# A change to a kernel

A Trainium2 kernel in raw Bass. Each change is traced through the code before it is run; then its result is given, and at the end why.

## The inputs

From the reference program:

~~~python
kernel_name = 'mk_early_fusion_d4_tok_img1024_r4_9e746f'
~~~

The reference program's inputs, by name, type and shape:

~~~text
x: float32 [16, 3, 96, 96]
txt: float32 [16, 77, 256]
L0_tok_W1: float32 [768, 256]
L0_tok_b1: float32 [256]
L0_tok_W2: float32 [256, 256]
L0_tok_b2: float32 [256]
L0_attn_W_dt: float32 [256, 256]
L0_attn_b_dt: float32 [256]
L0_attn_W_B: float32 [16, 256]
L0_attn_W_C: float32 [16, 256]
L0_attn_D_param: float32 [256]
L0_attn_A_log: float32 [256, 16]
L0_attn_gamma: float32 [256]
L0_attn_beta: float32 [256]
L0_ffn_gate_w: float32 [15, 256]
L0_ffn_fc1_w: float32 [15, 512, 256]
L0_ffn_fc1_b: float32 [15, 512]
L0_ffn_geglu_mult: float32 [15, 256]
L0_ffn_fc2_w: float32 [15, 256, 256]
L0_ffn_fc2_b: float32 [15, 256]
L0_ffn_s_fc1_w: float32 [1024, 256]
L0_ffn_s_fc1_b: float32 [1024]
L0_ffn_s_geglu_mult: float32 [512]
L0_ffn_s_fc2_w: float32 [256, 512]
L0_ffn_s_fc2_b: float32 [256]
L1_attn_W_f: float32 [768, 256]
L1_attn_b_f: float32 [768]
L1_attn_W_down: float32 [256, 384]
L1_ffn_W_fc: float32 [1024, 256]
L1_ffn_ln_w: float32 [1024]
L1_ffn_ln_b: float32 [1024]
L1_ffn_W_proj: float32 [256, 1024]
L2_attn_W_theta: float32 [64, 256]
L2_attn_W_phi: float32 [64, 256]
L2_attn_W_g: float32 [256, 256]
L2_ffn_w_gate: float32 [1024, 256]
L2_ffn_w_up: float32 [1024, 256]
L2_ffn_w_down: float32 [256, 1024]
L3_attn_params: float32 [16, 136]
L3_attn_Wv: float32 [256, 256]
L3_attn_bv: float32 [256]
L3_attn_Wo: float32 [256, 256]
L3_attn_bo: float32 [256]
L3_ffn_w_router: float32 [256, 8]
L3_ffn_w1: float32 [8, 256, 1024]
L3_ffn_b1: float32 [8, 1024]
L3_ffn_w2: float32 [8, 1024, 256]
L3_ffn_b2: float32 [8, 256]
~~~

## The kernel

This version passes the check below. Parts that the changes do not touch are left out, as marked.

~~~python
import numpy as np
import concourse.bass as bass
from concourse import mybir
from contextlib import ExitStack
F32 = mybir.dt.float32
F16 = mybir.dt.float16
I32 = mybir.dt.int32
U32 = mybir.dt.uint32
ALU = mybir.AluOpType
ACT = mybir.ActivationFunctionType
AX = mybir.AxisListType
NB = 16
L = 113
LP = 36
D = 256
KC = D // 128
GB = 4
NG = NB // GB
GT = GB * L
# ... lines 20 to 22 left out
def wait_alone(eng, core, sem, value):
    if not isinstance(value, int):
        value = eng.to_reg(value)
    eng.wait_ge(core.gate, 1)
    eng.wait_ge(sem, value)
class Chain:
    def __init__(self, eng, sem, base=0):
        self.eng, self.sem, self.base, self.n = eng, sem, base, 0
    def step(self, ins):
        ins.then_inc(self.sem, 1)
        self.n += 1
        self.eng.wait_ge(self.sem, self.base + self.n)
class Stage:
# ... lines 36 to 40 left out
    def sb(self, name, shape, dt=F32):
        return self.ctx.enter_context(self.nc.sbuf_tensor(f"{self.name}_{name}", shape, dt))
    def ps(self, name, shape, dt=F32):
        return self.ctx.enter_context(self.nc.psum_tensor(f"{self.name}_{name}", shape, dt))
# ... lines 45 to 58 left out
def split_weights(st, core, loads, again=()):
# ... lines 60 to 71 left out
    def on_scalar(act):
        for (name, dram, hi, lo), buf, landed in zip(loads, bufs, sems):
            act.wait_ge(landed, 16)
            act.activation(hi, buf[:], ACT.Copy, scale=WS).then_inc(hi_done, 1)
# ... lines 76 to 84 left out
def stage_constants(nc, core):
    with Stage(nc, "const") as st:
        zeroed, made, cast = st.sem("zeroed"), st.sem("made"), st.sem("cast")
        with nc.Block() as block:
            @block.gpsimd
            def _(pool):
                pool.memset(core.ident[:, :], 0.0).then_inc(zeroed, 1)
                pool.wait_ge(zeroed, 1)
                pool.affine_select(out=core.ident[:, :], in_=core.ident[:, :], compare_op=ALU.not_equal, fill=1.0,
# ... lines 94 to 98 left out
                pool.tensor_copy(core.ident16[:, :], core.ident[:, :]).then_inc(cast, 1)
                pool.sem_inc(core.gate, 1)
                pool.wait_ge(cast, 1)
def stage_tokens(nc, core, d, m):
# ... lines 103 to 105 left out
    with Stage(nc, "tok") as st:
# ... lines 107 to 113 left out
        hid = [st.ps(f"hid{j}", [128, 512]) for j in range(2)]
        emb = [st.ps(f"emb{j}", [128, D]) for j in range(2)]
# ... lines 116 to 123 left out
        w_sync, w_act, w_dve, (w_ready, w_n) = split_weights(st, core, [
            ("w1", d["w1"], w1_hi[:].rearrange("p c n -> p (c n)"), w1_lo[:].rearrange("p c n -> p (c n)")),
            ("pt", d["patches"], pt_hi[:].rearrange("p c n -> p (c n)"), pt_lo[:].rearrange("p c n -> p (c n)")),
# ... lines 127 to 130 left out
        with nc.Block() as block:
# ... lines 132 to 140 left out
            def _(act):
                w_act(act)
                act.wait_ge(consts, 16)
                for n, (c, s) in enumerate(units):
# ... lines 145 to 148 left out
                    act.activation(g_hi[:, c, s * HP:(s + 1) * HP], g[:, c, s * HP:(s + 1) * HP],
                                   ACT.Copy).then_inc(g_high, 1)
# ... lines 151 to 153 left out
            def _(dve):
# ... lines 155 to 160 left out
                def copy_tokens(at):
                    p, before = at.of(2)
                    dve.wait_ge(emb_ready[p], before + 1)
                    dve.tensor_scalar(core.h[0:LP, bass.ds(at.j, 1), :], emb[p][0:LP, :].unsqueeze(1),
# ... lines 165 to 172 left out
            def _(pe):
# ... lines 174 to 183 left out
                with pe.Fori(0, NB // 2) as i:
                    for j in range(2):
                        pe.wait_ge(emb_free[j], i)
                        tok = bass.ds(i * (2 * LP) + j * LP, LP)
# ... lines 188 to 224 left out
def stage_features(nc, core, name, src, affine=None, full=None, rows=None):
    with Stage(nc, name) as st:
        xr = [st.sb(f"xr{u}", [L, GB, D]) for u in range(2)]
        tp = [[st.ps(f"tp{u}{c}", [128, 512]) for c in range(KC)] for u in range(2)]
# ... lines 229 to 236 left out
        with nc.Block() as block:
            @block.vector
            def _(dve):
                for i in range(NG // 2):
                    for u in range(2):
                        if rows is not None:
                            dve.wait_ge(row_lo, i * 2)
                        for j in range(GB):
                            b = bass.ds(i * (2 * GB) + (u * GB + j), 1)
# ... lines 246 to 248 left out
                    for u in range(2):
                        for c in range(KC):
                            done = i * 4 + (u * KC + c + 1)
                            cols = bass.ds(i * (2 * GT) + u * GT, GT)
# ... lines 253 to 262 left out
            def _(pe):
                for i in range(NG // 2):
                    for u in range(2):
                        pe.wait_ge(tp_free[u], i * KC)
                        for j in range(GB):
                            pe.wait_ge(normed, i * 8 + (u * 4 + j + 1))
                            for c in range(KC):
                                last = pe.transpose(tp[u][c][:, j * L:(j + 1) * L], xr[u][:, j, c * 128:(c + 1) * 128],
                                                    core.ident[0:L, 0:L])
# ... lines 272 to 274 left out
            def _(act):
                for i in range(NG // 2):
                    for u in range(2):
                        for c in range(KC):
                            cols = bass.ds(i * (2 * GT) + u * GT, GT)
# ... lines 280 to 284 left out
                            else:
                                act.activation(core.xt_hi[:, c, cols], tp[u][c][:, 0:GT], ACT.Copy).then_inc(hi_done, 1)
                        if rows is not None:
                            act.wait_ge(stored[u], i * 16)
                            act.activation(parts[u][:, :, 0, :], xr[u][:], ACT.Copy).then_inc(row_hi, 1)
            if rows is not None:
# ... lines 291 to 298 left out
                def _(sp):
                    table = rows.rearrange("(g b t) n -> g t b n", b=GB, t=L)
                    with sp.Fori(0, NG // 2) as i:
                        for u in range(2):
                            sp.wait_ge(row_lo, i * 2 + (u + 1))
                            sp.dma_start(table[bass.ds(i * 2 + u, 1)].rearrange("a t b n -> (a t) b n"),
# ... lines 305 to 307 left out
def stage_norm_twice(nc, core, d_row):
    with Stage(nc, "twice") as st:
# ... lines 310 to 316 left out
        with nc.Block() as block:
# ... lines 318 to 338 left out
            def _(pool):
                pool.wait_ge(landed, 16)
                row = skip[:].unsqueeze(1).to_broadcast([L, GB // 2, D])
                for n in range(2 * NG):
                    b = slice(n * (GB // 2), (n + 1) * (GB // 2))
# ... lines 344 to 353 left out
def need(eng, sem, value):
    if not isinstance(value, int) or value > 0:
        eng.wait_ge(sem, value)
NS = 16
def stage_ssm_inputs(nc, core, d, ssm):
    with Stage(nc, "ssmin") as st:
# ... lines 360 to 362 left out
        alog = st.sb("alog", [128, KC * NS])
# ... lines 364 to 367 left out
        pd = [st.ps(f"pd{j}", [128, 512]) for j in range(2)]
        pb = [st.ps(f"pb{j}", [128, 512]) for j in range(2)]
# ... lines 370 to 377 left out
        with nc.Block() as block:
# ... lines 379 to 387 left out
            def _(pe):
                pe.wait_ge(w_ready, w_n)
                for i in range(NG):
                    cols = slice(i * GT, (i + 1) * GT)
# ... lines 392 to 400 left out
                    for k in range(KC):
                        last = mm3(pe, pb[i % 2][:, 0:GT], wb_hi[:, k, :], wb_lo[:, k, :],
# ... lines 403 to 405 left out
            def _(act):
# ... lines 407 to 409 left out
                act.activation(ssm.a[:], alog[:], ACT.Exp).then_inc(neg, 1)
                act.wait_ge(neg, 1)
                act.activation(ssm.a[:], ssm.a[:], ACT.Copy, scale=-1.0).then_inc(neg, 1)
                act.wait_ge(masks, 6)
                for i in range(NG):
# ... lines 415 to 427 left out
                    act.activation(q[:], pb[i % 2][:, 0:GT], ACT.Identity, scale=to_q[:]).then_inc(q_ready, 1)
                act.wait_ge(neg, 2)
            @block.vector
            def _(dve):
# ... lines 432 to 434 left out
                low_rows(dve, ch, row[:], low[:])
                ch.step(dve.tensor_scalar(to_parts[:], low[:], 1.0 / WS, None, ALU.mult))
                ch.step(dve.tensor_scalar(to_q[:], low[:], 2.0 / WS, -1.0 / WS, ALU.mult, ALU.add))
                dve.sem_inc(masks, 1)
                dve.wait_ge(landed, 32)
                for i in range(NG):
                    cols = slice(i * GT, (i + 1) * GT)
                    for c in range(KC):
                        dve.wait_ge(pd_abs, i * 2 + (c + 1))
                        dve.tensor_scalar(rz[c][:], pd[c][:, 0:GT], 1.0 / WS, b_dt[:, c:c + 1],
                                          ALU.mult, ALU.add).then_inc(pd_lin, 1)
                    for c in range(KC):
                        dve.wait_ge(ln_done, i * 2 + (c + 1))
                        dve.wait_ge(pd_lin, i * 2 + (c + 1))
                        dve.scalar_tensor_tensor(ssm.dt[:, c, cols], rz[c][:], 0.0, lz[c][:],
                                                 ALU.max, ALU.add).then_inc(dt_done, 1)
                    dve.wait_ge(q_ready, i + 1)
                    dve.scalar_tensor_tensor(ssm.bc[:, cols], pb[i % 2][:, 0:GT], to_parts[:], q[:], ALU.mult,
                                             ALU.subtract).then_inc(bc_ready, 1)
                    for c in range(KC):
                        dve.wait_ge(dt_done, i * 2 + (c + 1))
                        dve.tensor_tensor(ssm.dx[:, c, cols], ssm.dt[:, c, cols], ssm.dx[:, c, cols],
                                          ALU.mult).then_inc(dx_done, 1)
def stage_ssm_scan(nc, core, ssm):
    R = 4
# ... lines 460 to 470 stand in the diff
        def groups(eng, body):
            body(0, False)
            with eng.Fori(0, NG - 1) as i:
                body(i + 1, True)
        with nc.Block() as block:
            @block.gpsimd
            def _(pool):
                made = Chain(pool, sel_made)
                made.step(pool.memset(sel[:], 0.0))
                for part in range(2):
                    made.step(pool.affine_select(out=sel[:], in_=sel[:], compare_op=ALU.not_equal, fill=1.0,
                                                 base=-NS * part, pattern=[[-2 * NS, 2], [-1, NS], [0, 128]],
                                                 channel_multiplier=1))
                def body(q, behind):
                    for n in range(NS):
                        for c in range(KC):
                            m = q * UN + (n * KC + c)
                            r = (n * KC + c) % R
                            if c == 0:
                                pool.wait_ge(c_copied, q * NS + (n + 1))
                            need(pool, summed, m - (R - 1))
                            pool.wait_ge(scanned, m + 1)
                            pool.tensor_tensor(ch[r][:], hs[r][:], ct[n % 2][:], ALU.mult).then_inc(weighed, 1)
                groups(pool, body)
            @block.tensor
            def _(pe):
                pe.wait_ge(sel_made, 3)
                def spread(q, n):
                    cols = bass.ds(q * GT, GT)
# ... lines 500 to 507 stand in the diff
                        u = n * KC + c
                        pe.wait_ge(weighed, q * UN + (u + 1))
                        if n == 0:
                            need(pe, y_out, q * KC)
                        pe.matmul(py[c][:, 0:GT], core.ident[:], ch[u % R][:], start=n == 0,
                                  stop=n == NS - 1).then_inc(summed, 1)
# ... lines 514 to 522 stand in the diff
                    if behind:
                        collect(q - 1, NS - 1)
                    for n in range(NS):
                        if n + 1 < NS:
                            spread(q, n + 1)
                        if n:
                            collect(q, n - 1)
                        if n == 3 and behind:
                            turn(q - 1)
                groups(pe, body)
                collect(NG - 1, NS - 1)
# ... lines 534 to 540 stand in the diff
                        need(act, turned, q * KC)
                        act.activation(yt[c][:], py[c][:, 0:GT], ACT.Copy).then_inc(y_out, 1)
                def body(q, behind):
                    cols = bass.ds(q * GT, GT)
# ... lines 545 to 555 stand in the diff
                            copy_out(q - 1)
                groups(act, body)
# ... lines 558 to 571 stand in the diff
                    for n in range(NS):
                        dve.wait_ge(b_ready, q * NS + (n + 1))
                        for c in range(KC):
                            u = n * KC + c
                            need(dve, scanned, q * UN + (u + 1 - R))
                            dve.tensor_tensor(bx[u % R][:], pb[n % 2][:, 0:GT], ssm.dx[:, c, cols],
                                              ALU.mult).then_inc(drive, 1)
                        for c in range(KC):
                            u = n * KC + c
# ... lines 581 to 587 stand in the diff
                groups(dve, body)
                add_y(NG - 1)
class At:
    def __init__(self, i, c, n=4):
        self.i, self.c, self.n, self.j = i, c, n, i * n + c
    def of(self, depth):
        return self.c % depth, self.i * (self.n // depth) + self.c // depth
    def __add__(self, k):
        return At(self.i, self.c + k, self.n)
def steps(eng, n, body):
    for c in range(n % 4):
        body(At(0, c))
    with eng.Fori(0, n // 4) as i:
        for c in range(4):
            body(At(i, n % 4 + c))
class Moe:
    def __init__(self, name, experts, picks, in_chunks, hid_chunks, gelu, mult, norm):
        self.name, self.E, self.K, self.NF, self.FH = name, experts, picks, in_chunks, hid_chunks
        self.gelu, self.mult, self.norm = gelu, mult, norm
        self.blocks = (picks * T + 127 * experts) // 128
        self.blocks += 1 - self.blocks % 2
        self.halves = 2 if KC * in_chunks * 128 > 1024 else 1
        self.steps = experts * self.halves
    def buffers(self, nc, ctx):
        def sb(name, shape, dt):
            return ctx.enter_context(nc.sbuf_tensor(f"{self.name}_{name}", shape, dt))
        self.w1_hi, self.w1_lo = (sb(n, [128, self.E, KC, self.NF * 128], F16) for n in ("w1_hi", "w1_lo"))
        self.w2_hi, self.w2_lo = (sb(n, [128, self.E, self.FH, D], F16) for n in ("w2_hi", "w2_lo"))
        self.b1 = sb("b1", [128, self.E, self.NF], F32)
        self.router_hi, self.router_lo = (sb(n, [128, KC * self.E], F16) for n in ("router_hi", "router_lo"))
        self.b2_hi, self.b2_lo = (sb(n, [self.E, D], F16) for n in ("b2_hi", "b2_lo"))
# ... lines 619 to 622 left out
class MoeWeights:
# ... lines 624 to 635 left out
    def parts(self, at, w1, w2):
        m, n1, buf = self.m, self.n1, self.buf[at.of(self.depth)[0]]
        if m.halves == 2:
            half, expert = at.of(2)
            return [((w1, w2)[half][:, bass.ds(expert, 1), :], buf[:], None)]
        e = bass.ds(at.j, 1)
# ... lines 642 to 651 left out
    def load(self, sp, at):
        b, uses = at.of(self.depth)
        sp.wait_ge(self.lo_done[b], uses)
        sp.dma_start(self.buf[b][:].rearrange("p (a n) -> p a n", a=1),
                     self.d[self.m.name + "w"][:, bass.ds(at.j, 1), :]).then_inc(self.landed[b], 16)
    def high(self, act, at):
        b, uses = at.of(self.depth)
        act.wait_ge(self.landed[b], uses * 16 + 16)
        for dst, src, g in self.parts(at, self.w1h, self.w2h):
            ins = act.activation(dst, src.rearrange("p (a n) -> p a n", a=1), ACT.Copy if g is None
# ... lines 662 to 687 left out
def stage_route(nc, core, m, d):
    E, K, N = m.E, m.K, m.blocks
    with Stage(nc, m.name + "r") as st:
# ... lines 691 to 710 left out
        plog, ppos, ptot = (st.ps(n, [L, NB, E]) for n in ("plog", "ppos", "ptot"))
        pids = st.ps("pids", [128, N])
        pcomb = [st.ps(f"pcomb{u}", [E, 512]) for u in range(2)]
        pbias = [st.ps(f"pbias{u}", [L, 2, D]) for u in range(2)]
        (log_ready, log_out, shifted, exped, masks, hot_ready, counts, blocks_hot, blocks_numbered, lanes_hot, ids_ready,
         comb_done, turned, comb_high, comb_split) = (st.sem(n) for n in (
             "log_ready", "log_out", "shifted", "exped", "masks", "hot_ready", "counts", "blocks_hot", "blocks_numbered",
             "lanes_hot", "ids_ready", "comb_done", "turned", "comb_high", "comb_split"))
# ... lines 719 to 721 left out
        def hot_rows(dve, out, iota, number, q):
            n, shape = slice(q * GK, (q + 1) * GK), [L, GK, iota.shape[1]]
# ... lines 724 to 726 left out
        with nc.Block() as block:
            @block.gpsimd
            def _(pool):
# ... lines 730 to 742 left out
                for q in range(NG):
                    pool.wait_ge(blocks_hot, q + 1)
                    g = slice(q * GB, (q + 1) * GB)
# ... lines 746 to 748 left out
            def _(pe):
                for b in range(NB):
                    cols = slice(b * L, (b + 1) * L)
# ... lines 752 to 762 left out
                for q in range(NG):
                    if q >= 2:
                        pe.wait_ge(comb_split, q - 1)
                    for j in range(GB):
                        last = pe.transpose(pcomb[q % 2][:, j * L:(j + 1) * L], comb[:, q * GB + j, :],
                                            core.ident[0:L, 0:L])
                    last.then_inc(turned, 1)
                for pair in range(NB // 2):
# ... lines 771 to 773 left out
                    for j in range(2):
                        cols = slice((pair * 2 + j) * L, (pair * 2 + j + 1) * L)
# ... lines 776 to 786 left out
            def _(act):
                act.preload_act_table(ACT.Exp)
                act.wait_ge(log_ready, 1)
                act.activation(logit[:], plog[:], ACT.Copy, scale=1.0 / WS).then_inc(log_out, 1)
                act.wait_ge(shifted, 1)
                act.activation(prob[:], part[:], ACT.Exp).then_inc(exped, 1)
                for q in range(NG):
                    act.wait_ge(turned, q + 1)
                    act.activation(comb_hi[:, q * GT:(q + 1) * GT], pcomb[q % 2][:, 0:GT],
                                   ACT.Copy).then_inc(comb_high, 1)
# ... lines 797 to 883 left out
def stage_experts(nc, core, m):
    N, NF, FH = m.blocks, m.NF, m.FH
    with Stage(nc, m.name + "x") as st:
# ... lines 887 to 895 left out
        pt = [st.ps(f"pt{p}", [128, 1024], F16) for p in two]
        ph = [st.ps(f"ph{p}", [128, NF, 128]) for p in two]
        py = [st.ps(f"py{p}", [128, 512]) for p in two]
        idx_ready, gathered, turned = ([st.sem(f"{n}{p}") for p in four] for n in ("idx_ready", "gathered", "turned"))
        xb_ready, h_ready, b1_ready, gate_ready, a_ready, hi_ready, lo_ready, y_ready, y_out, stored = (
            [st.sem(f"{n}{p}") for p in two] for n in (
                "xb_ready", "h_ready", "b1_ready", "gate_ready", "a_ready", "hi_ready", "lo_ready", "y_ready",
                "y_out", "stored"))
        with nc.Block() as block:
            @block.gpsimd
            def _(pool):
                def gather(at):
                    p, before = at.of(4)
                    wait_alone(pool, core, turned[p], before)
                    pool.tensor_copy(idx[p][:], m.ids[:, bass.ds(at.j, 1)]).then_inc(idx_ready[p], 1)
                    wait_alone(pool, core, idx_ready[p], before + 1)
                    pool.indirect_dma_start(xg[p][:], None, m.rows[:, :],
                                            bass.IndirectOffsetOnAxis(ap=idx[p][:, 0:1], axis=0)
                                            ).then_inc(gathered[p], 16)
                def bias(at):
                    p, before = at.of(2)
                    e = pool.value_load(m.expert[0:1, bass.ds(at.j, 1)], min_val=0, max_val=m.E - 1)
                    wait_alone(pool, core, lo_ready[p], before)
                    pool.tensor_copy(b1[p][:], m.b1[:, bass.ds(e, 1), :]).then_inc(b1_ready[p], 1)
# ... lines 920 to 928 left out
            def _(pe):
                def experts(at, n):
                    return nc.values_load_multi_w_load_instructions(
                        m.expert[0:1, bass.ds(at.j, n)], engines=[mybir.EngineType.PE], min_val=0,
                        max_val=m.E - 1)[1]
                def turn(at):
                    (p, before), (q, uses) = at.of(2), at.of(4)
                    pe.wait_ge(gathered[q], uses * 16 + 16)
                    pe.wait_ge(xb_ready[p], before)
                    for c in range(2 * KC):
                        last = pe.transpose(pt[p][:, c * 128:(c + 1) * 128],
                                            xg[q][:].bitcast(F16)[:, c * 128:(c + 1) * 128], core.ident16[:])
                    last.then_inc(turned[q], 1)
                def first(at, e):
# ... lines 943 to 945 left out
                    for f in range(NF):
                        for k in range(KC):
                            w = [w[:, bass.ds(e, 1), k, f * 128:(f + 1) * 128].rearrange("p a n -> p (a n)")
# ... lines 949 to 952 left out
                def second(at, e):
                    p, before = at.of(2)
                    pe.wait_ge(y_out[p], before)
                    pe.wait_ge(hi_ready[p], before + 1)
                    pe.wait_ge(lo_ready[p], before + 1)
                    for f in range(FH):
                        w = [w[:, bass.ds(e, 1), f, :].rearrange("p a n -> p (a n)") for w in (m.w2_hi, m.w2_lo)]
                        last = mm3(pe, py[p][:, 0:D], a_hi[p][:, f, :], a_lo[p][:, f, :], w[0], w[1],
                                   f == 0, f == FH - 1)
                    last.then_inc(y_ready[p], 1)
                def step(at, ahead, e):
                    turn(at + 2)
# ... lines 965 to 971 left out
                turn(At(0, 0))
                turn(At(0, 1))
                first(At(0, 0), experts(At(0, 0), 1)[0])
                several(At(0, 0), rest)
                with pe.Fori(0, (N - 2) // 8) as i:
# ... lines 977 to 982 left out
            def _(act):
                def take_tokens(at):
                    (p, before), (q, uses) = at.of(2), at.of(4)
                    act.wait_ge(turned[q], uses + 1)
                    act.wait_ge(h_ready[p], before)
                    act.activation(xb[p][:].rearrange("p c n -> p (c n)"), pt[p][:, 0:2 * KC * 128],
                                   ACT.Copy).then_inc(xb_ready[p], 1)
                def hidden(at):
# ... lines 991 to 993 left out
                    if m.gelu:
# ... lines 995 to 1001 left out
                        act.activation(a_hi[p][:], act32[p][:], ACT.Copy).then_inc(hi_ready[p], 1)
# ... lines 1003 to 1017 left out
            def _(dve):
# ... lines 1019 to 1037 left out
                def output(at):
# ... lines 1039 to 1041 left out
                    dve.tensor_scalar(yo[p][:], py[p][:, 0:D], 1.0 / (WS * WS), None,
                                      ALU.mult).then_inc(y_out[p], 1)
# ... lines 1044 to 1050 left out
            def _(sp):
                def store(at):
                    p, before = at.of(2)
                    sp.wait_ge(y_out[p], before + 1)
                    sp.dma_start(m.out[bass.ds(at.j * 128, 128), :], yo[p][:]).then_inc(stored[p], 16)
# ... lines 1056 to 1058 left out
class Combine:
    def __init__(self, st, m):
# ... lines 1061 to 1063 left out
        self.added, self.picks_added = st.sem("added"), st.sem("picks_added")
    def gather(self, pool, core):
        m = self.m
        for b in range(NB):
            j = b % GB
            if b >= GB:
                wait_alone(pool, core, self.added, b - GB + 1)
            for k in range(m.K):
                pool.indirect_dma_start(self.got[j][k][:], None, m.out[:, :],
                                        bass.IndirectOffsetOnAxis(ap=m.slot[:, b, k:k + 1], axis=0)
                                        ).then_inc(self.gathered[j], 16)
    def add(self, dve, core, q, j):
        m = self.m
        dve.wait_ge(self.gathered[j], (q + 1) * (16 * m.K))
        b = bass.ds(q * GB + j, 1)
# ... lines 1079 to 1085 left out
        ins.then_inc(self.added, 1)
# ... lines 1087 to 1097 left out
def stage_shared(nc, core, d, m):
    FC = 4
    with Stage(nc, "shared") as st:
# ... lines 1101 to 1105 left out
        two, R = range(2), 3
        gate, a32 = ([st.sb(f"{n}{r}", [128, GT]) for r in range(R)] for n in ("gate", "a32"))
        a_hi, a_lo = ([st.sb(f"{n}{p}", [128, FC, GT], F16) for p in two] for n in ("a_hi", "a_lo"))
        px, pg = ([st.ps(f"{n}{r}", [128, 512]) for r in range(R)] for n in ("px", "pg"))
# ... lines 1110 to 1120 left out
        with nc.Block() as block:
# ... lines 1122 to 1131 left out
            def _(pe):
                pe.wait_ge(w_ready, w_n)
                pe.wait_ge(gained, 2)
                def features(q):
                    cols = slice(q * GT, (q + 1) * GT)
                    for f in range(FC):
                        n = q * FC + f
                        if n >= R:
                            pe.wait_ge(a_ready, n - R + 1)
                        for out, ff, sem in ((pg[n % R], FC + f, g_ready), (px[n % R], f, x_ready)):
# ... lines 1142 to 1165 left out
            def _(act):
# ... lines 1167 to 1170 left out
                act.activation(b2_hi[:], b2_scaled[:], ACT.Copy).then_inc(gained, 1)
                def high(q, f):
# ... lines 1173 to 1177 left out
                    act.activation(a_hi[q % 2][:, f, :], a32[n % R][:], ACT.Copy).then_inc(hi_ready, 1)
                for q in range(NG):
                    for f in range(FC):
                        n = q * FC + f
                        act.wait_ge(g_ready, n + 1)
                        if n >= R:
                            act.wait_ge(a_ready, n - R + 1)
# ... lines 1185 to 1190 left out
            def _(dve):
# ... lines 1192 to 1207 left out
                def add(q):
                    for j in range(GB):
                        p, b = j % 2, q * GB + j
                        dve.wait_ge(combine.added, b + 1)
# ... lines 1212 to 1214 left out
                for q in range(NG):
                    for f in range(FC):
# ... lines 1217 to 1219 left out
                        if n >= R:
                            dve.wait_ge(lo_ready, n - R + 1)
# ... lines 1222 to 1229 left out
def stage_gru(nc, core, d):
    EC = 3
    LS = L + 1
    with Stage(nc, "gru") as st:
# ... lines 1234 to 1237 left out
        keep, drive, hs = ([st.sb(f"{n}{p}", [128, GB, LS]) for p in two] for n in ("keep", "drive", "hs"))
# ... lines 1239 to 1243 left out
        k_ready, x_ready, sig_ready, sum_ready, drive_ready, scanned, hi_ready, lo_ready = (
            st.sem(n) for n in ("k_ready", "x_ready", "sig_ready", "sum_ready", "drive_ready", "scanned",
# ... lines 1246 to 1254 left out
        with nc.Block() as block:
# ... lines 1256 to 1291 left out
            def _(act):
                w_act(act)
                act.wait_ge(small, 16)
                act.activation(nbf[:], bf[:], ACT.Copy, scale=-1.0).then_inc(negated, 1)
# ... lines 1296 to 1309 left out
                def round_state(n):
                    q, e = unit(n)
                    act.wait_ge(scanned, n + 1)
# ... lines 1313 to 1315 left out
                    act.activation(h_hi[q % 2][:, e, :, :], hs[n % 2][:], ACT.Copy).then_inc(hi_ready, 1)
# ... lines 1317 to 1322 left out
            def _(dve):
# ... lines 1324 to 1326 left out
                def scan(n):
# ... lines 1328 to 1334 left out
                    dve.tensor_tensor_scan(hs[p][:].rearrange("p b t -> p (b t)"),
                                           keep[p][:].rearrange("p b t -> p (b t)"),
                                           drive[p][:].rearrange("p b t -> p (b t)"), 0.0,
                                           ALU.mult, ALU.add).then_inc(scanned, 1)
# ... lines 1339 to 1400 left out
def stage_bit_gelu(nc, core, d):
    FC, HF = 8, 1024
    with Stage(nc, "bg") as outer:
# ... lines 1404 to 1409 left out
        with Stage(nc, "bgm") as st:
# ... lines 1411 to 1414 left out
            half = st.sb("half", [L, 1])
# ... lines 1416 to 1418 left out
            pt = [st.ps(f"pt{p}", [128, 512]) for p in two]
# ... lines 1420 to 1438 left out
            with nc.Block() as block:
# ... lines 1440 to 1444 left out
                def _(pool):
                    pool.memset(half[:], -0.5).then_inc(half_made, 1)
                    pool.wait_ge(half_made, 1)
                    with pool.Fori(0, NB) as b:
                        pool.wait_ge(eps_added, b + 1)
                        pool.tensor_tensor(rs[:], mv[:, 1:2], half[:], ALU.pow).then_inc(pow_ready, 1)
# ... lines 1451 to 1484 left out
                def _(act):
# ... lines 1486 to 1490 left out
                    def features(q, u, f):
# ... lines 1492 to 1499 left out
                        act.activation(a_hi[u][:, f, :], full[f % 2][:], ACT.Copy).then_inc(hi_ready, 1)
# ... lines 1501 to 1543 left out
def stage_linear_attention(nc, core, d):
    Z = 64
    W2 = Z + D
    with Stage(nc, "la") as st:
# ... lines 1548 to 1563 left out
        with nc.Block() as block:
# ... lines 1565 to 1608 left out
            def _(act):
                w_act(act)
                with act.Fori(0, NG) as q:
# ... lines 1612 to 1614 left out
                    act.activation(th_hi[:], pth[:, 0:GT], ACT.Copy, scale=1.0 / WS).then_inc(th_high, 1)
                    for j in range(GB):
# ... lines 1617 to 1619 left out
                        act.activation(pg_hi[p][:], ppg[p][:, 0:W2], ACT.Copy, scale=1.0 / WS).then_inc(g_high[p], 1)
                        act.wait_ge(m_ready[p], before + 1)
                        act.wait_ge(o_ready[p], before)
                        act.activation(m_hi[p][:], pm[p][:, 0:D], ACT.Copy, scale=1.0 / 16).then_inc(m_high[p], 1)
# ... lines 1624 to 1648 left out
def stage_bit_glu(nc, core, d):
    FC, HF = 8, 1024
    with Stage(nc, "glu") as outer:
# ... lines 1652 to 1660 left out
        with Stage(nc, "gluq") as st:
# ... lines 1662 to 1665 left out
            pt = [[st.ps(f"pt{u}{c}", [128, 512], F16) for c in range(KC)] for u in two]
            normed, chain_sem, rounded, t_ready = (st.sem(n) for n in ("normed", "chain", "rounded", "t_ready"))
            copied = [st.sem(f"copied{u}") for u in two]
            with nc.Block() as block:
# ... lines 1670 to 1703 left out
                def _(act):
                    for q in range(NG):
                        for c in range(KC):
                            act.wait_ge(t_ready, q * KC + c + 1)
                            act.activation(xq[:, c, q * GT:(q + 1) * GT].rearrange("p (j t) -> p j t", t=L),
                                           pt[q % 2][c][:].rearrange("p (j t) -> p j t", t=128)[:, :, 0:L],
                                           ACT.Copy).then_inc(copied[q % 2], 1)
        with Stage(nc, "glum") as st:
# ... lines 1712 to 1719 left out
            pt = [st.ps(f"pt{p}", [128, FC, 128], F16) for p in two]
# ... lines 1721 to 1725 left out
            with nc.Block() as block:
                @block.tensor
                def _(pe):
                    def turn(at):
                        p, uses = at.of(2)
                        pe.wait_ge(quant, at.j + 1)
                        need(pe, copied[p], uses)
                        for f in range(FC):
                            last = pe.transpose(pt[p][:, f, 0:L], qi[p][:, f * 128:(f + 1) * 128],
                                                core.ident16[0:L, 0:L])
                        last.then_inc(t_ready[p], 1)
# ... lines 1737 to 1769 left out
                def _(act):
                    def gate(at):
                        p = at.of(2)[0]
                        act.activation(dg[p][:].unsqueeze(1), deq[:, bass.ds(at.j, 1), 0:1],
                                       ACT.Copy).then_inc(dg_done, 1)
# ... lines 1775 to 1779 left out
                    def copy_turned(at):
# ... lines 1781 to 1783 left out
                        act.activation(qt[p][:, :, 0:L], pt[p][:, :, 0:L], ACT.Copy).then_inc(copied[p], 1)
# ... lines 1785 to 1827 left out
def stage_attention(nc, core, d, m):
    H, HD = 16, 16
    HG = 4
    MS = 64.0
    with Stage(nc, "mha") as st:
# ... lines 1833 to 1854 left out
        pacc, pt = st.ps("pacc", [128, 512]), st.ps("pt", [128, L])
# ... lines 1856 to 1879 left out
        with nc.Block() as block:
# ... lines 1881 to 1903 left out
            def _(pe):
# ... lines 1905 to 1932 left out
                def turn_peaks(j):
                    need(pe, peaks_ready, j + 1)
                    need(pe, am_ready, j)
                    pe.transpose(pt[:], peaks8[:].rearrange("p a h -> p (a h)"),
                                 core.ident[0:L, 0:L]).then_inc(mt_ready, 1)
# ... lines 1938 to 1991 left out
                def turn(at, now, ahead1, ahead2, behind):
                    j, p = at.j, at.c % 2
                    if now:
                        second_pass(j, p, 0)
                    if ahead1:
                        first_pass(j + 1, 1 - p, 0)
                    if now:
                        second_pass(j, p, 2)
                    if now:
                        weigh_v(j, p, 0)
                        weigh_v(j, p, 1)
                    if behind:
                        project_out(j - 1)
                    if ahead1:
                        first_pass(j + 1, 1 - p, 2)
                    if ahead2:
                        project_u(j + 2)
                    if ahead1:
                        project_v(j + 1)
                    if ahead1:
                        turn_peaks(j + 1)
                    if now:
                        weigh_v(j, p, 2)
                        weigh_v(j, p, 3)
                turns(pe, prologue, turn)
            @block.scalar
            def _(act):
# ... lines 2019 to 2027 left out
                def take_qm(j):
                    act.wait_ge(mt_ready, j + 1)
                    need(act, am_ready, j)
                    act.activation(qm[:], pt[:], ACT.Identity, scale=to_qm[:]).then_inc(qm_ready, 1)
# ... lines 2032 to 2035 left out
                def round_prob(j, g):
                    act.wait_ge(exped, j * 4 + (g + 1))
                    need(act, pv_done, j * 4 + (g - 3))
                    act.activation(prob_hi[g][:], prob[g % 2][:], ACT.Copy).then_inc(p_high, 1)
                def take_o(j):
                    act.wait_ge(o_made, j + 1)
                    need(act, out_ready, j)
                    act.activation(ot_hi[:], o[:], ACT.Copy).then_inc(oh_ready, 1)
# ... lines 2044 to 2051 left out
                def turn(at, now, ahead1, ahead2, behind):
                    j, p = at.j, at.c % 2
                    if now:
                        exponential(j, 0)
                        exponential(j, 1)
                        round_prob(j, 0)
                        round_prob(j, 1)
                        take_v(j)
                    if behind:
                        take_o(j - 1)
                    if now:
                        exponential(j, 2)
                        exponential(j, 3)
                        round_prob(j, 2)
                        round_prob(j, 3)
                        mw.high(act, at)
                    if ahead2:
                        take_q(j + 2)
                    if ahead1:
                        take_qm(j + 1)
                turns(act, prologue, turn)
            @block.vector
            def _(dve):
# ... lines 2075 to 2133 left out
                def turn(at, now, ahead1, ahead2, behind):
                    j, p = at.j, at.c % 2
                    if behind:
                        normalize(j - 1)
                    if now:
                        split_v(j)
                    if ahead1:
                        maxima(j + 1, 1 - p, 0)
                        maxima(j + 1, 1 - p, 1)
                    if behind:
                        split_o(j - 1)
                    if now:
                        mw.low(dve, at)
                    if behind:
                        add(j - 1)
                    if ahead1:
                        maxima(j + 1, 1 - p, 2)
                        maxima(j + 1, 1 - p, 3)
                        repeat_peaks(j + 1, 1 - p)
                    if ahead2:
                        split_u(j + 2, p)
                    if ahead1:
                        split_peaks(j + 1, 1 - p)
                turns(dve, prologue, turn)
def block_attention0(nc, core, d):
    with ExitStack() as ctx:
        ssm = Core()
        sb = lambda n, s, dt=F32: ctx.enter_context(nc.sbuf_tensor(f"ssm_{n}", s, dt))
        ssm.dt, ssm.dx = sb("dt", [128, KC, T]), sb("dx", [128, KC, T])
        ssm.bc, ssm.a = sb("bc", [128, T], F16), sb("a", [128, KC * NS])
# ... lines 2164 to 2175 left out
        core = Core()
        def sb(name, shape, dt=F32):
            return ctx.enter_context(nc.sbuf_tensor(name, shape, dt))
        core.h = sb("h", [L, NB, D])
        core.xt_hi, core.xt_lo = sb("xt_hi", [128, KC, T], F16), sb("xt_lo", [128, KC, T], F16)
        core.ident, core.ident16 = sb("ident", [128, 128]), sb("ident16", [128, 128], F16)
        core.ones16, core.eps = sb("ones16", [128, 128], F16), sb("eps", [128, 1])
        core.ones = sb("ones", [128, 128])
        core.mean, core.rstd = sb("mean", [L, NB]), sb("rstd", [L, NB])
        core.gate = nc.alloc_semaphore("gate", Stage.available.pop(0))
# ... lines 2186 to 2233 left out
def head_factors(params):
    H, HD = 16, 16
    rows, cols = np.tril_indices(HD)
# ... lines 2237 to 2242 left out
        for half in range(2):
            out[k:k + HD, c, 32 * j + 16 * half:32 * j + 16 * half + HD] = tril[h]
    return out.reshape(128, -1)
def layout(i):
    i = {k: np.asarray(v) for k, v in i.items()}
    P = 16
    x = i["x"]
    B, C, H, W = x.shape
    pt = x.reshape(B, C, H // P, P, W // P, P).transpose(0, 2, 4, 1, 3, 5).reshape(B * 36, C * P * P)
# ... lines 2252 to 2296 left out
~~~

## The check

Each version is built for the chip and then run in the instruction-level simulator with its race detector on. The run must end, and the outputs must be finite and agree with the reference within bounds. A version can fail by a data race, a semaphore race, a deadlock, NaN or inf, wrong values, a read of memory that it has not written, or a refusal by the build. The simulator fills memory that was never written with NaN and refuses most reads of bytes that still belong to an earlier tile.

## Change 1, to the kernel above

~~~diff
--- before.py
+++ after.py
@@ -460,11 +460,11 @@
     UN = KC * NS
     with Stage(nc, "scan") as st:
         sel = st.sb("sel", [128, 2, NS, 128], F16)
-        abar = [st.sb(f"abar{r}", [128, GB, L]) for r in range(R)]
         bx, hs, ch = ([st.sb(f"{n}{r}", [128, GT]) for r in range(R)] for n in ("bx", "hs", "ch"))
         ct, yt = ([st.sb(f"{n}{r}", [128, GT]) for r in range(2)] for n in ("ct", "yt"))
-        pb, pc, py = ([st.ps(f"{n}{j}", [128, 512]) for j in range(2)] for n in ("pb", "pc", "py"))
-        pt = [st.ps(f"pt{j}", [128, GB, 128]) for j in range(2)]
+        pb, py = ([st.ps(f"{n}{j}", [128, 512]) for j in range(2)] for n in ("pb", "py"))
+        pc, pt = st.ps("pc", [128, 512]), st.ps("pt", [128, GB, 128])
+        abar = [st.ps(f"abar{c}", [128, 512]) for c in range(KC)]
         (sel_made, zeroed, b_ready, c_ready, c_copied, decay, drive, scanned, weighed, summed, y_out, turned,
          added) = (st.sem(n) for n in ("sel_made", "zeroed", "b_ready", "c_ready", "c_copied", "decay", "drive",
                                        "scanned", "weighed", "summed", "y_out", "turned", "added"))
@@ -500,8 +500,8 @@
                     need(pe, drive, q * UN + KC * (n - 1))
                     pe.matmul(pb[n % 2][:, 0:GT], sel[:, 0, n, :], ssm.bc[:, cols], start=True,
                               stop=True).then_inc(b_ready, 1)
-                    need(pe, c_copied, q * NS + (n - 1))
-                    pe.matmul(pc[n % 2][:, 0:GT], sel[:, 1, n, :], ssm.bc[:, cols], start=True,
+                    need(pe, c_copied, q * NS + n)
+                    pe.matmul(pc[:, 0:GT], sel[:, 1, n, :], ssm.bc[:, cols], start=True,
                               stop=True).then_inc(c_ready, 1)
                 def collect(q, n):
                     for c in range(KC):
@@ -514,9 +514,9 @@
                 def turn(q):
                     for c in range(KC):
                         pe.wait_ge(y_out, q * KC + (c + 1))
-                        need(pe, added, q * KC)
+                        need(pe, added, q * KC + c)
                         for j in range(GB):
-                            last = pe.transpose(pt[c][0:L, j, :], yt[c][:, j * L:(j + 1) * L], core.ident[:])
+                            last = pe.transpose(pt[0:L, j, :], yt[c][:, j * L:(j + 1) * L], core.ident[:])
                         last.then_inc(turned, 1)
                 def body(q, behind):
                     spread(q, 0)
@@ -534,7 +534,7 @@
                 turn(NG - 1)
             @block.scalar
             def _(act):
-                act.wait_ge(zeroed, R)
+                act.wait_ge(zeroed, KC)
                 def copy_out(q):
                     for c in range(KC):
                         act.wait_ge(summed, q * UN + (UN - KC + c + 1))
@@ -545,11 +545,11 @@
                     for n in range(NS):
                         act.wait_ge(c_ready, q * NS + (n + 1))
                         need(act, weighed, q * UN + KC * (n - 1))
-                        need(act, scanned, q * UN + (KC * (n + 1) - R))
-                        act.activation(ct[n % 2][:], pc[n % 2][:, 0:GT], ACT.Copy).then_inc(c_copied, 1)
+                        act.activation(ct[n % 2][:], pc[:, 0:GT], ACT.Copy).then_inc(c_copied, 1)
                         for c in range(KC):
                             u = n * KC + c
-                            act.activation(abar[u % R][:, :, 1:L],
+                            need(act, scanned, q * UN + (u + 1 - KC))
+                            act.activation(abar[c][:, 0:GT].rearrange("p (b t) -> p b t", t=L)[:, :, 1:L],
                                            ssm.dt[:, c, cols].rearrange("p (b t) -> p b t", t=L)[:, :, 1:L],
                                            ACT.Exp, scale=ssm.a[:, c * NS + n:c * NS + n + 1]).then_inc(decay, 1)
                         if n == 1 and behind:
@@ -558,14 +558,14 @@
                 copy_out(NG - 1)
             @block.vector
             def _(dve):
-                for r in range(R):
-                    dve.memset(abar[r][:, :, 0:1], 0.0).then_inc(zeroed, 1)
+                for c in range(KC):
+                    dve.memset(abar[c][:, 0:GT].rearrange("p (b t) -> p b t", t=L)[:, :, 0:1], 0.0).then_inc(zeroed, 1)
                 def add_y(q):
                     for c in range(KC):
                         dve.wait_ge(turned, q * KC + (c + 1))
                         b = bass.ds(q * GB, GB)
                         half = slice(c * 128, (c + 1) * 128)
-                        dve.tensor_tensor(core.h[:, b, half], core.h[:, b, half], pt[c][0:L, :, :],
+                        dve.tensor_tensor(core.h[:, b, half], core.h[:, b, half], pt[0:L, :, :],
                                           ALU.add).then_inc(added, 1)
                 def body(q, behind):
                     cols = bass.ds(q * GT, GT)
@@ -581,7 +581,7 @@
                             dve.wait_ge(drive, q * UN + (u + 1))
                             dve.wait_ge(decay, q * UN + (u + 1))
                             need(dve, weighed, q * UN + (u + 1 - R))
-                            dve.tensor_tensor_scan(hs[u % R][:], abar[u % R][:].rearrange("p b t -> p (b t)"),
+                            dve.tensor_tensor_scan(hs[u % R][:], abar[c][:, 0:GT],
                                                    bx[u % R][:], 0.0, ALU.mult, ALU.add).then_inc(scanned, 1)
                         if n == 5 and behind:
                             add_y(q - 1)
~~~

### Trace

1. The diff, hunk by hunk.
 - Allocation: `abar` moves from R=4 SBUF tiles to KC=2 PSUM tiles [128, 512]. `pc` and `pt` drop from two PSUM tiles each to one each.
 - `spread`: the wait on `c_copied` goes from `q * NS + (n - 1)` to `q * NS + n`, and the matmul writes the single `pc`.
 - `turn` (tensor engine): the wait on `added` goes from `q * KC` to `q * KC + c`, and the transposes write the single `pt`.
 - Scalar: `zeroed` is awaited to KC.
 - Scalar body: the `scanned` wait moves from before the `ct` copy to before each `abar` activation, as `u + 1 - KC`. The output is `abar[c]`.
 - Vector: KC memsets of column 0 of each sequence; `add_y` reads the single `pt`.
 - Vector scan: reads `abar[c][:, 0:GT]`.

2. PSUM space. GT = 4*113 = 452 fp32 = 1808 bytes, inside one 2 KiB bank. `pb` 2 + `py` 2 + `pc` 1 + `pt` 1 (4*128*4 = 2048 bytes) + `abar` 2 = 8 banks. Before it was 2+2+2+2 = 8. It fits, and SBUF use shrinks.

3. Legality of the new operands. ScalarE writes fp32 `abar` and VectorE memsets fp32 in PSUM. Both are 4-byte writes, which the PSUM page of the Trainium skill allows. The scan reads `abar[c]` from PSUM and `bx[u % R]` from SBUF. Is that more than one PSUM tensor input? No: `bx` is allocated with `st.sb`. `tensor_tensor(core.h, core.h, pt)` also has one PSUM input. Closed.

4. Is every byte of `abar[c][:, 0:GT]` written before the scan? The memset writes t=0 of each of the 4 sequences, and the activation writes t=1..112 of each. `act.wait_ge(zeroed, KC)` comes before the activations, and the scan waits `decay`, `q * UN + (u + 1)`. Two memsets raise `zeroed` to 2 = KC. Closed.

5. Reuse of `abar[c]`. Unit u = 2n + c overwrites the tile that unit u-2 used. The activation waits `scanned` >= q*32 + u - 1, so units 0..u-2 have been scanned. For q=0: u=0 and u=1 need -1 and 0, both skipped by `need`; u=2 needs 1; u=31 needs 30. At q=1, u=0 needs 31, which is unit 30 of q=0, the last user of `abar[0]`. The activation and the scan therefore never meet in one bank. Can this stall? The scan of u-2 needs `decay` for u-2, activated earlier in ScalarE order. No cycle.

6. Reuse of `pc`. `spread(q, n)` waits `c_copied` >= 16q + n, so every copy before n is done. For `spread(0, 1)` the value is 1, from the copy of (0, 0), which needs `c_ready` 1 from `spread(0, 0)`. For a middle one, `spread(0, 8)` needs copy 7. That copy needs `weighed` >= 2*6 = 12, and unit 11 weighed needs `summed` >= 8. PE has by then issued `collect` for n = 0..5, so 12 increments are in its stream. At a group boundary, `spread(1, 0)` needs 16, the copy of (0, 15). That copy needs `weighed` >= 28; unit 27 needs `summed` >= 24, and `collect` through n=14 gives 30. The overwrite is ordered and this wait can be met.

7. The `scanned` wait removed before the `ct` copy. Did it protect `ct`? `ct[n % 2]` is read by the pool multiplications of n-2, and `need(act, weighed, q * UN + KC * (n - 1))` covers both of its units. The removed wait belonged to the four-deep `abar`. Closed.

8. The single `pt`, ordering side. `turn(q)` at c=1 overwrites what `add_y(q)` at c=0 reads, and the new value `q * KC + c` demands that add first. For c=0 it asks for all 2q earlier adds. As a guard against overwriting it is exact. The remaining question is whether the add can happen while PE waits.

9. Where PE stands. In `body(q, behind)` with q=1, PE runs `spread(1, 0)`, `collect(0, 15)`, then the loop:
 - n=0: `spread(1, 1)`.
 - n=1: `spread(1, 2)`, `collect(1, 0)`.
 - n=2: `spread(1, 3)`, `collect(1, 1)`.
 - n=3: `spread(1, 4)`, `collect(1, 2)`, then `if n == 3 and behind: turn(q - 1)`, which is `turn(0)`.
 At this point `b_ready` can have reached 16 + 5 = 21 and no more.

10. `turn(0)`, c=0: `y_out` >= 1 comes from `copy_out(0)`, which ScalarE runs at n=1. `added` >= 0 passes. Four transposes go out and `turned` becomes 1. Then c=1: `y_out` >= 2 is met, and `need(pe, added, q * KC + c)` asks for `added` >= 1. Nothing has added yet, so PE waits. The old value was 0 here and passed.

11. Who increments `added`? The printed increment is the one in `add_y`, `ALU.add).then_inc(added, 1)`, on VectorE. Its call in the body is `if n == 5 and behind: add_y(q - 1)`, after the `bx` products and the scans of n=5. To reach it VectorE must pass `dve.wait_ge(b_ready, q * NS + (n + 1))` at n=5, which is `b_ready` >= 16 + 6 = 22.

12. Who brings `b_ready` to 22? `spread(1, 5)`, which PE issues at its loop step n=4, after `turn(0)`. The wait of step 10 stands in front of it in the PE stream, so it is never issued. VectorE waits for `b_ready` 22 and PE waits for `added` 1. Could another queue break the cycle? The pool only produces `weighed`, and ScalarE only `c_copied`, `decay` and `y_out`. None of them feeds `added` or `b_ready`. `added` stays 0.

13. Does timing matter? No. At q=0 `behind` is False, so no turn runs and the first group completes. The first pass of the `Fori` meets the cycle on every schedule. The closing `turn(NG - 1)` would be harmless, since `add_y(NG - 1)` there follows no further `b_ready` wait, but it is never reached.

14. Weighing. Space, PSUM operands, the `abar` handover, the `pc` handover and the `ct` reuse all close. The single `pt` closes as a data order, but the add that frees it lies two units further on in VectorE's stream than PE can feed. No unordered access is found before that point. The forecast is a hang in the scan stage at q=1, with PE in `turn(0)` at c=1 and VectorE at n=5.

Verdict before the run: it deadlocks (chance of passing: 2 in 100).

### Result

The version deadlocked.

~~~text
DeadlockException: Deadlock detected!
simulate(): machine quiescent with 13 timeline(s) still parked — deadlock:
  Core 0: PE waits for DVE, DVE waits for PE.
  The program has branches, so an instruction said to be still to come may never run.
  Core 0: PE is stuck at I-1953 (Matmult, kernel.py:519): scan_added (Sem183) is 0 and must be >= 1. DVE I-2855 (TensorTensor, kernel.py:568) would add 1, but comes 11 instructions after I-2834, where DVE is stuck; 3 more instructions would add to it.
  Core 0: DVE is stuck at I-2834 (EventSemaphore, just before kernel.py:577): scan_b_ready (Sem173) is 21 and must be >= 22. PE I-1872 (Matmult, kernel.py:501) adds 1 on each pass of its loop, and PE is stuck in that loop at I-1953; 15 more instructions would add to it.
  Core 0: ACT is stuck at I-2355 (EventSemaphore, just before kernel.py:548): scan_c_ready (Sem174) is 21 and must be >= 22. PE I-1876 (Matmult, kernel.py:504) adds 1 on each pass of its loop, and PE is stuck in that loop at I-1953; 15 more instructions would add to it.
  Core 0: SP is stuck at I-3081 (EventSemaphore): barrier_Pool_Activation
~~~

## Trying a fix

Steps 9 to 12 found this: PE I-1953 waits in `turn` for `scan_added` 1, while DVE I-2834 waits at n=5 for `scan_b_ready` 22, stuck at 21. The add must precede that wait: move `add_y(q - 1)` to n=4, keeping the exact `added` guard.

~~~diff
--- before.py
+++ after.py
@@ -584,5 +584,5 @@
                             dve.tensor_tensor_scan(hs[u % R][:], abar[c][:, 0:GT],
                                                    bx[u % R][:], 0.0, ALU.mult, ALU.add).then_inc(scanned, 1)
-                        if n == 5 and behind:
+                        if n == 4 and behind:
                             add_y(q - 1)
                 groups(dve, body)
~~~

At n=4 VectorE needs `b_ready` 16q + 5, supplied by `spread(q, 4)` before `turn(q - 1)`. Its last scan needs `weighed` 32q + 6, which `collect(q, 2)` already awaited, and `decay` through unit 9, whose copy needs the same count. The first add then frees `pt` for c=1. The guards stay exact and no space changes. The remaining risk is a fault in the new PSUM sharing that the hang hid. Chance of passing: 92 in 100.

The patched version passed the check.

The run confirms that adding after n=4 removes the hang and that the shared PSUM tiles pass together; no single hunk was tested alone, and the patched version was not run on a chip. It cures the fault, giving up one step of slack before the add. The cause's "must precede that wait" is too strong: calling `turn` on PE at n=4, behind `spread(q, 5)`, also meets the printed waits.

## Why change 1 failed

The deciding rule is the code's: each engine's waits hold back what follows in its stream. A wait whose only satisfying increment stands behind work that the waiting engine has yet to issue closes a cycle.

In the original kernel `pt[c]` had a tile per half, and the wait was `q * KC`, so both halves could be turned before either was added.

The Trainium skill's page on debugging hangs names unsatisfiable semaphore waits as a cause of kernel hangs, so a chip would hang too (not run).

The trace in hindsight. Steps 9 to 12 decided it, and the message bears them out.

One false side remark, harmless to the cycle: step 12 says "The pool only produces `weighed`"; the pool also raises `sel_made`, to 3, through `made.step`, before its loop. It feeds neither `added` nor `b_ready`.

The patched version keeps `abar[c]`, the single `pc` and the single `pt`. Its pass fits the closures of steps 2 to 8 without proving each of them. No step leaned on a left-out line.

To carry over. When a double-buffered tile shared by two engines is cut to one and the free-wait tightened to match, find where the freeing instruction stands in the other engine's stream, and check that nothing that it or the work ahead of it waits for, directly or through a third engine, can come only from work behind the new wait.
